# A change to a kernel

A Trainium2 kernel in raw Bass. Each change is traced through the code before it is run; then its result is given, and at the end why.

## The inputs

From the reference program:

~~~python
kernel_name = 'mk_rec_standalone_d1_rec_r8_8636de'
_drawn_inputs = setup_inputs
def setup_inputs(seed: int=0):
    np.random.seed(seed)
    _w = jnp.asarray
    def _rec_inputs():
        import jax
        import jax.numpy as jnp
        _rk = jax.random.key(seed)
        r_bottom_output = -0.000185639 + 0.999941 * jax.random.normal(jax.random.fold_in(_rk, 1), (2048, 27, 128), jnp.float32)
        return r_bottom_output
    r_bottom_output = _rec_inputs()
    def _L0_rec_setup():
        import jax, jax.numpy as jnp
        import numpy as np
        BATCH, NUM_INPUTS, EMB = (4096, 27, 128)
        TOP_SIZES = [1024, 1024, 512, 256, 1]
        INPUT_DIMS = NUM_INPUTS * (NUM_INPUTS - 1) // 2 + EMB + 1
        _TRIL_R, _TRIL_C = np.tril_indices(NUM_INPUTS, k=-1)
        key = jax.random.key(seed)
        ks = jax.random.split(key, 12)
        inp = {'bottom_output': jax.random.normal(ks[0], (BATCH, NUM_INPUTS, EMB), jnp.float32)}
        dims = [INPUT_DIMS] + TOP_SIZES
        for i in range(5):
            fan_in, fan_out = (dims[i], dims[i + 1])
            W = jax.random.normal(ks[1 + 2 * i], (fan_out, fan_in), jnp.float32) * np.sqrt(2.0 / (fan_in + fan_out))
            b = jax.random.normal(ks[2 + 2 * i], (fan_out,), jnp.float32) * np.sqrt(1.0 / fan_out)
            if i == 0:
                W = W.at[:, -1].set(0.0)
            inp[f'W{i}'] = W
            inp[f'b{i}'] = b
        return inp
    _L0_rec_all = _L0_rec_setup()
    _L0_rec_in = {k: v for k, v in _L0_rec_all.items() if k in ('W0', 'b0', 'W1', 'b1', 'W2', 'b2', 'W3', 'b3', 'W4', 'b4')}
    del _L0_rec_all
    return {'r_bottom_output': r_bottom_output, 'L0_rec_W0': _L0_rec_in['W0'], 'L0_rec_b0': _L0_rec_in['b0'], 'L0_rec_W1': _L0_rec_in['W1'], 'L0_rec_b1': _L0_rec_in['b1'], 'L0_rec_W2': _L0_rec_in['W2'], 'L0_rec_b2': _L0_rec_in['b2'], 'L0_rec_W3': _L0_rec_in['W3'], 'L0_rec_b3': _L0_rec_in['b3'], 'L0_rec_W4': _L0_rec_in['W4'], 'L0_rec_b4': _L0_rec_in['b4']}
def setup_inputs(seed=0):
    import zlib
    import numpy as np
    out = dict(_drawn_inputs(seed))
    spreads = {}
    factors = {'L0_rec_b0': 8.0, 'L0_rec_b1': 8.0, 'L0_rec_b2': 4.431}
    for name, (base, spread) in spreads.items():
        noise = np.random.default_rng([zlib.crc32(name.encode()), seed]).standard_normal(out[name].shape)
        drawn = base * np.exp(spread * noise) if base else spread * noise
        out[name] = jnp.asarray(drawn.astype(out[name].dtype))
    for name, factor in factors.items():
        out[name] = (out[name] * factor).astype(out[name].dtype)
    return out
~~~

## The kernel

This version passes the check below. Parts that the changes do not touch are left out, as marked.

~~~python
import numpy as np
import concourse.bass as bass
from concourse import mybir
from contextlib import ExitStack
BATCH, INPUTS, EMB = 2048, 27, 128
SIZES = [1024, 1024, 512, 256]
P = 128
CHUNK = 512
CHUNKS = BATCH // CHUNK
SUB = 128
SUBS = CHUNK // SUB
GROUP = 4
QUAD = P // GROUP
SLICE_GROUPS = 8
HALF_GROUPS = SLICE_GROUPS // 2
SCOLS = SLICE_GROUPS * GROUP * INPUTS
EVEN = INPUTS + INPUTS % 2
GCOLS = GROUP * EVEN
USED = (GROUP - 1) * QUAD + INPUTS
BANK = 512
SLICES_SUB = SUB // (GROUP * SLICE_GROUPS)
SLICES = SUBS * SLICES_SUB
HALVES = 2 * SLICES
# ... lines 24 to 27 left out
PAIR_SLOTS = sum(n * side * side for n, side in SQUARES + (CORNERS,)) + INPUTS * ENDS
PAIR_OPS = len(SQUARES) + 2
PAIR_TILES = 3
PAIRS_TILE = PAIR_SLOTS // PAIR_TILES
assert PAIR_SLOTS == PAIR_TILES * PAIRS_TILE and PAIRS_TILE < P
KT0 = 1 + PAIR_TILES
ZERO_ROW = PAIRS_TILE
XSLOTS = 4
# ... lines 36 to 41 stand in the diff
assert SIZES[0] == KT1 * P == KT3 * SIZES[3] == LOAD and MT1 % 2 == 0 and SLICES % XSLOTS == 0
def slot_pairs():
    slots = []
# ... lines 45 to 51 left out
def pair_features():
# ... lines 53 to 55 left out
    for n, (i, j) in enumerate(slot_pairs()):
        lo, hi = min(i, j), max(i, j)
# ... lines 58 to 63 left out
def rec_program(nc, x_t, x0_t, w0, w1, w2, w3, w4, biases, b4, out):
# ... lines 65 to 68 left out
    with ctx:
        def sb(name, shape, dt=f32):
            return ctx.enter_context(nc.sbuf_tensor(name, shape, dt))
        def sem(name):
            return ctx.enter_context(nc.semaphore(name))
        with nc.sbuf_tensor("w0raw", [P, KT0, SIZES[0]], f32) as w0raw, \
                nc.sbuf_tensor("w2raw", [P, KT2 * SIZES[2]], f32) as w2raw, \
                nc.sbuf_tensor("w3raw", [P, KT3 * SIZES[3]], f32) as w3raw:
            pass
        w0l, w2l = sb("w0l", [P, KT0, SIZES[0]], f32r), sb("w2l", [P, KT2 * SIZES[2]], f32r)
        w3l = sb("w3l", [P, KT3 * SIZES[3]], f32r)
        w0h, w2h = sb("w0h", [P, KT0, SIZES[0]], f32r), sb("w2h", [P, KT2 * SIZES[2]], f32r)
        w3h = sb("w3h", [P, KT3 * SIZES[3]], f32r)
        w1s = sb("w1s", [P, 2, 2, KT1 * P], f32r)
        w1_parts = nc.dram_tensor("w1_parts", [MT1, P, 2, KT1 * P], f32, kind="Internal").ap()
        w4raw = sb("w4raw", [P, MT3, 1])
        w4s = sb("w4s", [P, MT3, 2], f32r)
        stage = sb("stage", [P, 2, LOAD])
# ... lines 87 to 107 stand in the diff
        small_in = sem("small_in")
        w0_in = [sem(f"w0_in{n}") for n in range(W0_LOADS)]
        w2_in, w3_in = [sem(f"w2_in{n}") for n in range(W2_LOADS)], sem("w3_in")
        w_in = [sem(f"w_in{i}") for i in range(2)]
        x_in = [sem(f"x_in{i}") for i in range(XSLOTS)]
        x0_in = sem("x0_in")
        ident_zero, ident_done, zero_done = sem("ident_zero"), sem("ident_done"), sem("zero_done")
        table_in = sem("table_in")
        xpads_zero, pads_done = sem("xpads_zero"), sem("pads_done")
        w0_hi, w0_done = sem("w0_hi"), sem("w0_done")
        w1_hi, w1_done = sem("w1_hi"), sem("w1_done")
# ... lines 119 to 121 left out
        w1_in = [sem(f"w1_in{i}") for i in range(2)]
        w4_hi, w4_done = sem("w4_hi"), sem("w4_done")
        xpad_done = sem("xpad_done")
        xh_done, xl_done = sem("xh_done"), sem("xl_done")
        gram_done, grams_out, half_sums = sem("gram_done"), sem("grams_out"), sem("half_sums")
        turned_done, pairs_done = sem("turned_done"), sem("pairs_done")
        pairs_t, pairs_hi, pairs_lo = sem("pairs_t"), sem("pairs_hi"), sem("pairs_lo")
        dense_hi, dense_done = sem("dense_hi"), sem("dense_done")
        left_done, left_relu = sem("left_done"), sem("left_relu")
# ... lines 131 to 136 stand in the diff
                eng.wait_ge(s, value)
        def at_first(c):
# ... lines 139 to 144 stand in the diff
        def w2_part(buf, n):
            return buf[:, n * LOAD:(n + 1) * LOAD]
        def parts(g, p):
# ... lines 148 to 150 left out
        def refilled(c, m):
            return 16 * (MT1 // 2 * (c - 1) + m // 2 + 1)
        EARLY = 2
        def nth(c, layer, m, more=True):
            if layer == 0 and m < EARLY:
                return m if at_first(c) else TILES * c + (m - EARLY if m == 0 else m)
            first = {0: 0, 1: MT0, 2: MT0 + MT1, 3: MT0 + MT1 + MT2 + (1 if more else 0)}
            return TILES * c + first[layer] + m
        def slot(layer, m, more=True):
            return nth(0, layer, m, more) % 2 if (layer, m) != (0, 1) else 1
# ... lines 161 to 180 left out
        LEFT, RIGHT = slice(0, CHUNK // 2), slice(CHUNK // 2, CHUNK)
# ... lines 182 to 188 left out
        def columns(c):
            return RIGHT if at_first(c) else slice(0, CHUNK)
# ... lines 191 to 200 left out
        def first_grams(s):
            return grams2[:, :, :, :, :].rearrange("p a g t n -> p (a g t) n") if s % 2 else grams[:, :, :]
        block = ctx.enter_context(nc.Block())
# ... lines 204 to 209 stand in the diff
            half_at, turn_at = plans[c]
            step = 0
            def passed(steps):
                nonlocal step
                for step in range(step, step + steps):
                    if step in half_at:
                        on_half(half_at[step])
                    if step in turn_at:
                        on_turn(turn_at[step])
                    on_step(step)
                step += 1
            for m in range(EARLY, MT0):
                passed(KT0)
                on_tile(0, m)
            for m in range(MT1):
                passed(KT1)
                on_tile(1, m)
                if m:
                    passed(MT2)
                after_tile(m)
            passed(MT2)
        @block.sync
        def _(sp):
# ... lines 233 to 241 left out
            def load_x0(g):
                ge(sp, dense_done, g)
                sp.dma_start(x0raw[:, :], x0_t[g, :, :]).then_inc(x0_in, 16)
            def load_w1(m):
                if m >= 2:
                    sp.wait_ge(w1_done, m - 1)
                sp.dma_start(stage[:, m % 2, :], w1[m, :, :]).then_inc(w_in[m % 2], 16)
            def keep_w1(m):
                sp.wait_ge(w1_done, m + 1)
                sp.dma_start(w1_parts[m, :, :, :], w1s[:, m % 2, :, :].bitcast(f32)).then_inc(w1_kept[m % 2], 16)
            def refill_w1(c, m):
# ... lines 253 to 258 stand in the diff
                    sp.dma_start(bias[:, :], biases).then_inc(small_in, 16)
                    sp.dma_start(w4raw[:, :, :], w4).then_inc(small_in, 16)
                    sp.dma_start(bias4[:, :], b4.to_broadcast([P, 1])).then_inc(small_in, 16)
                if p in W0_AFTER:
                    n = W0_AFTER.index(p)
                    sp.dma_start(w0_piece(w0raw, n), w0_piece(w0.rearrange("k p m -> p k m"), n)).then_inc(w0_in[n], 16)
# ... lines 265 to 274 left out
            sp.dma_start(w3raw[:, :], w3).then_inc(w3_in, 16)
            load_x0(1)
            def body(c):
                more, later = c + 1 < CHUNKS, c + 2 < CHUNKS
                for m in range(2 if c else 0):
                    refill_w1(c, m)
                if c == 0:
                    x_before_keep = {0: (4, 5), 1: (6, 7, 8), 2: (9, 10), 3: (11, 12), 4: (13, 14), 5: (15,)}
# ... lines 283 to 289 stand in the diff
                        keep_w1(m)
                        if m + 2 < MT1:
                            load_w1(m + 2)
                    else:
                        if m + 2 < MT1:
                            refill_w1(c, m + 2)
                        for p in loads_at(m) if more else []:
                            load_x(c + 1, p)
                    if later and m == 3:
                        load_x0(c + 2)
                if later:
                    for p in range(XSLOTS):
# ... lines 302 to 310 stand in the diff
            pool.wait_ge(ident_zero, 1)
            pool.affine_select(out=ident[:, :], in_=ident[:, :], compare_op=ALU.not_equal, fill=1.0, base=0,
                               pattern=[[-1, P]], channel_multiplier=1).then_inc(ident_done, 1)
        @block.scalar
        def _(act):
            def grams_from_psum(g, h):
                n = HALVES * g + h
                act.wait_ge(gram_done, n + 1)
# ... lines 319 to 321 left out
                for q in range(GROUP):
# ... lines 323 to 325 left out
                    last = act.activation(grams2[rows, h // 2 % 2, at:at + HALF_GROUPS, :, :],
                                          src[:, :, :, q * EVEN:q * EVEN + INPUTS], ACT.Copy)
                last.then_inc(grams_out, 1)
            def first_from_psum(p):
# ... lines 330 to 334 left out
                for q in range(GROUP):
                    rows = slice(q * QUAD, (q + 1) * QUAD)
                    src = first_banks(p)[rows, :, 0:HALF_GROUPS * GROUP * INPUTS]
                    src = src.rearrange("p b (g c) -> p b g c", c=GROUP * INPUTS)
                    dst = first_grams(s)[rows, at:at + SLICE_GROUPS, :].rearrange("p (b g) n -> p b g n", b=2)
                    last = act.activation(dst, src[:, :, :, q * INPUTS:(q + 1) * INPUTS], ACT.Copy)
                last.then_inc(grams_out, 2)
            def pairs_hi_part(g, s, first=False):
                act.wait_ge(pairs_t, SUBS * g + s + 1)
# ... lines 344 to 354 stand in the diff
                act.wait_ge(left_done, m + 1)
                ge(act, left_split, m - 1)
                act.activation(act_out[:, m % 2, LEFT], work[:, m % 2, LEFT], ACT.Relu, bias=bias[:, m:m + 1])\
                   .then_inc(left_relu, 1)
            def w0_hi_part(n):
                act.wait_ge(w0_in[n], 16)
                act.activation(w0_piece(w0h, n), w0_piece(w0raw, n), ACT.Copy).then_inc(w0_hi, 1)
            def w2_hi_part(n):
                act.wait_ge(w2_in[n], 16)
                act.activation(w2_part(w2h, n), w2_part(w2raw, n), ACT.Copy).then_inc(w2_hi, 1)
            def w3_hi_part():
                act.wait_ge(w3_in, 16)
                act.activation(w3h[:, :], w3raw[:, :], ACT.Copy).then_inc(w3_hi, 1)
            def w1_hi_part(m):
                act.wait_ge(w_in[m % 2], kept(m))
                if m >= 2:
# ... lines 371 to 376 stand in the diff
            act.wait_ge(zero_done, 2)
            for p in range(SLICES):
                first_from_psum(p)
# ... lines 380 to 392 left out
            def body(c, more):
                def on_half(h):
                    if more:
                        grams_from_psum(c + 1, h)
                def on_turn(s):
# ... lines 398 to 424 stand in the diff
        def _(dve):
            for i in range(XSLOTS):
                dve.memset(xpad[:, 2 * i:2 * i + 2, :, INPUTS:], 0.0).then_inc(xpads_zero, 1)
            def input_parts(g, p):
                n = SLICES * g + p
                hi, lo = xs[:, p % XSLOTS, 0, :, 0:INPUTS], xs[:, p % XSLOTS, 1, :, 0:INPUTS]
                dve.wait_ge(x_in[p % XSLOTS], 16 * (SLICES // XSLOTS * g + p // XSLOTS + 1))
# ... lines 432 to 495 left out
            def pairs_lo_part(g, s, first=False):
                dve.wait_ge(pairs_hi, SUBS * g + s + 1)
                at = slice(s * SUB, (s + 1) * SUB)
                src = pair_bank(first)[0:PAIRS_TILE, 0:PAIR_TILES * SUB].rearrange("p (t b) -> p t b", b=SUB)
# ... lines 500 to 514 stand in the diff
                full, hi, lo = act_out[:, m % 2, LEFT], h1h[:, m, LEFT], h1l[:, m, LEFT]
                dve.wait_ge(left_relu, m + 1)
                dve.tensor_copy(hi, full).then_inc(left_hi, 1)
                dve.wait_ge(left_hi, m + 1)
                dve.tensor_tensor(lo, full, hi.bitcast(f32), ALU.subtract).then_inc(left_split, 1)
# ... lines 520 to 586 left out
            def body(c, more):
                def on_half(h):
                    if more:
                        half_point(c + 1, h)
                def on_turn(s):
                    if more:
                        pairs_lo_part(c + 1, s)
                def on_tile(layer, m):
                    if layer == 0:
                        split(c, 0, m, h1h[:, m, :], h1l[:, m, :])
                        if c and m == EARLY + 1:
                            answers(c - 1)
                        if c == 0 and m == MT0 - 1:
                            w1_lo_part(1)
                    else:
                        split(c, 1, m, h2h[:, m % 2, :], h2l[:, m % 2, :])
                def after_tile(m):
# ... lines 604 to 619 stand in the diff
                    input_parts(c + 2, 0)
                for m in range(MT3):
# ... lines 622 to 628 stand in the diff
                if not more:
                    answers(c)
            for m in range(EARLY):
                split(0, 0, m, h1h[:, m, :], h1l[:, m, :])
            for c in range(CHUNKS):
                body(c, c + 1 < CHUNKS)
        @block.tensor
        def _(pe):
            def product(dst, wh, wl, ah, al, start, stop):
                pe.matmul(dst, wl, ah, start=start, stop=False)
                pe.matmul(dst, wh, ah, start=False, stop=False)
                return pe.matmul(dst, wh, al, start=False, stop=stop)
# ... lines 641 to 649 left out
            def gram_half(g, h, turned_before):
# ... lines 651 to 654 left out
                for j in range(HALF_GROUPS):
                    k = h % 2 * HALF_GROUPS + j
                    four = slice(k * GROUP, (k + 1) * GROUP)
                    last = pe.matmul(gps[0:USED, j // 2, j % 2 * 2 * P:j % 2 * 2 * P + 2 * GCOLS],
                                     xs[:, p % XSLOTS, 0, four, :].rearrange("p b n -> p (b n)")[:, 0:USED],
                                     xs[:, p % XSLOTS, :, four, 0:EVEN], start=True, stop=True)
                last.then_inc(gram_done, 1)
            def transpose_pairs(g, s, halves_before, first=False):
                pe.wait_ge(pairs_done, PAIR_OPS * (SUBS * g + s + 1))
                if first:
                    ge(pe, pairs_lo, s)
                else:
                    pe.wait_ge(grams_out, HALVES * g + halves_before)
                for t in range(PAIR_TILES):
# ... lines 669 to 676 stand in the diff
                                   featH[rows, k, samples], featL[rows, k, samples], k == 0, k == KT0 - 1)
                    if k < KT0 - 1:
                        after_step()
                return last
            def layer0_left(m):
                if m == 0:
                    pe.wait_ge(grams_out, 2 * (SLICES - 1))
                    pe.wait_ge(dense_done, 1)
                    pe.wait_ge(pairs_lo, SUBS // 2)
# ... lines 686 to 692 stand in the diff
                    pe.wait_ge(pairs_lo, SUBS * (c + 1))
                if at_first(c) and m < EARLY:
# ... lines 695 to 701 stand in the diff
                        pe.wait_ge(w1_done, m + 1)
                    else:
                        pe.wait_ge(w1_in[m % 2], refilled(c, m))
                    pe.wait_ge(relu_done, nth(c, 1, m) - 1)
                if m == 0 and at_first(c):
                    pe.wait_ge(left_split, k + 1)
                if m == 0:
                    pe.wait_ge(split_done, nth(c, 0, max(k, EARLY)) + (k >= EARLY))
                cols = slice(k * P, (k + 1) * P)
                last = product(work[:, m % 2, :], w1s[:, m % 2, 0, cols], w1s[:, m % 2, 1, cols],
# ... lines 712 to 717 stand in the diff
                    pe.wait_ge(w2_done, k // 2 + 1)
                for m in range(MT2):
                    cols = slice(k * SIZES[2] + m * P, k * SIZES[2] + (m + 1) * P)
                    last = product(acc[:, m, :], w2h[:, cols], w2l[:, cols], h2h[:, k % 2, :], h2l[:, k % 2, :],
                                   k == 0, k == KT2 - 1)
                    if k == KT2 - 1:
                        last.then_inc(tile_done, 1)
                    after_step()
            def layer3(c, m):
                for k in range(KT3):
                    if m == 0:
                        pe.wait_ge(split_done, nth(c, 2, k) + 1)
                    cols = slice(k * SIZES[3] + m * P, k * SIZES[3] + (m + 1) * P)
                    last = product(acc[:, m, :], w3h[:, cols], w3l[:, cols], h1h[:, H3 + k, :], h1l[:, H3 + k, :],
# ... lines 732 to 756 left out
            def body(c, more):
                half_at, turn_at = plans[c]
                step = 0
                def after_step():
# ... lines 761 to 763 left out
                    if more and step in turn_at:
                        transpose_pairs(c + 1, turn_at[step], before(c, step)[0])
                    step += 1
                if c == 0:
                    pe.wait_ge(pads_done, XSLOTS)
                for m in range(EARLY, MT0):
                    layer0(c, m, after_step)
# ... lines 771 to 783 stand in the diff
                    pe.wait_ge(w3_done, 1)
                for m in range(MT3):
                    layer3(c, m)
                if more:
# ... lines 788 to 792 left out
def kernel(**inputs):
# ... lines 794 to 796 left out
    W = [np.ascontiguousarray(inputs[f"L0_rec_W{i}"]) for i in range(5)]
    b = [np.ascontiguousarray(inputs[f"L0_rec_b{i}"]) for i in range(5)]
    xs = x.reshape(GROUP, QUAD, CHUNKS * SUBS, INPUTS, EMB)
# ... lines 800 to 804 left out
    w1 = W[1].reshape(MT1, P, KT1, P).transpose(0, 3, 2, 1).reshape(MT1, P, KT1 * P)
# ... lines 806 to 811 left out
    def given(name, a):
        arrays[name] = np.ascontiguousarray(a)
        return nc.dram_tensor(name, arrays[name].shape, mybir.dt.from_np(a.dtype), kind="ExternalInput").ap()
# ... lines 815 to 820 left out
~~~

## The check

Each version is built for the chip and then run in the instruction-level simulator with its race detector on. The run must end, and the outputs must be finite and agree with the reference within bounds. A version can fail by a data race, a semaphore race, a deadlock, NaN or inf, wrong values, a read of memory that it has not written, or a refusal by the build. The simulator fills memory that was never written with NaN and refuses most reads of bytes that still belong to an earlier tile. The race detector takes semaphore waits and drains, with what follows from them, as order. Queue order serves between TensorE's matmuls and transposes, except in the row-tile case below; on another engine it does not order a compute instruction's write after an earlier compute instruction's read, whatever the distance. It also counts as data races, when nothing orders them, two engines on one PSUM bank and 32-partition quadrant, reads included; two matmuls from different row tiles of one tiling mode into one bank and quadrant; and two Pool instructions in which different Q7 cores both read or both write the same 16 partitions, the cores being counted from each operand's start partition. A wait on an engine's compute instruction covers its earlier compute instructions. Most reads of SBUF or PSUM bytes last written under another tensor's name are refused, padding included.

## Change 1, to the kernel above

~~~diff
--- before.py
+++ after.py
@@ -36,6 +36,15 @@
 KT1, KT2, KT3 = SIZES[0] // P, SIZES[1] // P, SIZES[2] // P
 MT0, MT1, MT2, MT3 = (s // P for s in SIZES)
 TILES = MT0 + MT1 + MT2 + MT3
+SETS = MT1 // 2
+HALF = CHUNK // 2
+KQ = KT1 // 2
+WQ = KQ * P
+L0_ORDER = [t for i in range(SETS) for t in (i, SETS + i)]
+L1_ORDER = [t for i in range(SETS) for t in (SETS + i, i)]
+BLOCKS = ("P1", "P5", "P6", "P2", "P7", "P4", "P3")
+SUMS = ("U2", "U4", "C11", "U3", "C22", "C21", "C12")
+READ_BY = {"P5": "C22", "P6": "U2", "P2": "C11", "P7": "U3", "P4": "C21", "P3": "C12"}
 LOAD = 1024
 W0_LOADS = KT0
 W2_LOADS = KT2 * SIZES[2] // LOAD
@@ -87,21 +96,35 @@
         bias = sb("bias", [P, MT0 + MT1 + MT2 + MT3])
         bias4 = sb("bias4", [P, 1])
         ident = sb("ident", [P, P])
+        with nc.sbuf_tensor("tf", [P, KQ, 4, HALF], f32) as tf:
+            pass
+        with nc.sbuf_tensor("tl", [P, KQ, 4, HALF], f32r) as tl, nc.sbuf_tensor("th", [P, KQ, 4, HALF], f32r) as th:
+            pass
         xraw = sb("xraw", [P, XSLOTS, SCOLS])
-        with nc.sbuf_tensor("xpad", [P, 2 * XSLOTS, SLICE_GROUPS * GROUP, QUAD], f32) as xpad:
-            pass
-        xs = sb("xs", [P, XSLOTS, 2, SLICE_GROUPS * GROUP, QUAD], f32r)
         x0raw = sb("x0raw", [P, CHUNK])
         grams2 = sb("grams2", [P, 2, SLICE_GROUPS, 2, INPUTS])
         grams = sb("grams", [P, SUB // GROUP, INPUTS])
         turned = sb("turned", [P, INPUTS, QUAD])
         pairs = sb("pairs", [P, PAIR_TILES * PAIRS_TILE])
+        under = XSLOTS * SCOLS + CHUNK + 2 * SLICE_GROUPS * 2 * INPUTS + SUB // GROUP * INPUTS + INPUTS * QUAD \
+            + PAIR_TILES * PAIRS_TILE
+        sb("t_rest", [P, 2 * KQ * 4 * HALF - under])
+        with nc.sbuf_tensor("sf", [P, 2, 4, WQ], f32) as sf:
+            pass
+        with nc.sbuf_tensor("sl", [P, 2, 4, WQ], f32r) as sl, nc.sbuf_tensor("sh", [P, 2, 4, WQ], f32r) as sh:
+            pass
+        with nc.sbuf_tensor("xpad", [P, 2 * XSLOTS, SLICE_GROUPS * GROUP, QUAD], f32) as xpad:
+            pass
+        xs = sb("xs", [P, XSLOTS, 2, SLICE_GROUPS * GROUP, QUAD], f32r)
         featH, featL = sb("featH", [P, KT0, CHUNK], f32r), sb("featL", [P, KT0, CHUNK], f32r)
         h1h, h1l = sb("h1h", [P, MT0, CHUNK], f32r), sb("h1l", [P, MT0, CHUNK], f32r)
         h2h, h2l = sb("h2h", [P, 2, CHUNK], f32r), sb("h2l", [P, 2, CHUNK], f32r)
         act_out = sb("act_out", [P, 2, CHUNK])
-        y = stage[0:1, :, :].rearrange("o a b -> o (a b)")
+        y = sb("y", [1, CHUNK])
         H3 = MT0 - MT2
+        LAST = CHUNKS - 1
+        P1_OUT, U2, U3, U4 = (w0raw[:, 0, n * HALF:(n + 1) * HALF] for n in range(4))
+        a22 = h1l[:, 0:KQ, HALF:].rearrange("p k (t c) -> p k t c", t=2)
         work = ctx.enter_context(nc.psum_tensor("work", [P, 2, BANK], f32))
         acc = ctx.enter_context(nc.psum_tensor("acc", [P, 4, BANK], f32))
         gps = ctx.enter_context(nc.psum_tensor("gps", [P, 2, BANK], f32))
@@ -131,6 +154,11 @@
         left_hi, left_split = sem("left_hi"), sem("left_split")
         tile_done, relu_done = sem("tile_done"), sem("relu_done")
         hi_done, split_done = sem("hi_done"), sem("split_done")
+        raw_in, a22_in = [sem(f"raw_in{i}") for i in range(2)], sem("a22_in")
+        s_sums, s_hi, s_lo = sem("s_sums"), sem("s_hi"), sem("s_lo")
+        b12_kept, t_sums, t_hi, t_lo = sem("b12_kept"), sem("t_sums"), sem("t_hi"), sem("t_lo")
+        late_hi = sem("late_hi")
+        block_done, copy_done, sum_done = sem("block_done"), sem("copy_done"), sem("sum_done")
         logits_done, y_done, out_done = sem("logits_done"), sem("y_done"), sem("out_done")
         def ge(eng, s, value):
             if not (isinstance(value, int) and value <= 0):
@@ -139,6 +167,22 @@
             return isinstance(c, int) and c == 0
         def by_sample(buf, p):
             return buf[:, p % XSLOTS, :].rearrange("p (b n) -> p b n", n=INPUTS)
+        def nth_block(i, name):
+            return len(BLOCKS) * i + BLOCKS.index(name) + 1
+        def nth_sum(i, name):
+            return len(SUMS) * i + SUMS.index(name) + 1
+        def place(i, name):
+            n = nth_block(i, name) - 1
+            bank = (gps[:, 0, :], work[:, 0, :], gps[:, 1, :], work[:, 1, :])[n % 4]
+            return bank[:, n // 4 % 2 * HALF:(n // 4 % 2 + 1) * HALF]
+        def tiles(c, layer, m, more=True):
+            return nth(c, layer, m, more) + 1 - (MT1 if c == LAST and layer >= 2 else 0)
+        def tile0(c, m):
+            return L0_ORDER[m] if c == LAST else m
+        def split_columns(c, layer, m):
+            if c == LAST and layer == 0 and m % 2 == 0:
+                return LEFT
+            return columns(c) if layer == 0 else slice(0, CHUNK)
         def w0_piece(buf, n):
             width = SIZES[0] // W0_LOADS
             return buf[:, :, n * width:(n + 1) * width]
@@ -204,6 +248,8 @@
         W1_AT = {38: 2, 50: 3, 62: 4, 74: 5, 86: 6, 98: 7}
         W2_AT = {34: 0, 54: 1, 78: 2, 102: 3}
         W3_AT = 106
+        S_SUM_AT = {107: 0, 108: 1, 109: 2, 110: 3}
+        S_PART_AT = {110: 0, 111: 1}
         assert all(L0_STEPS + KT1 + (KT1 + MT2) * (m - 2) < at < L0_STEPS + KT1 + (KT1 + MT2) * (m - 1) - MT2
                    for at, m in W1_AT.items())
         def interleave(c, on_half, on_turn, on_tile, after_tile, on_step=lambda step: None):
@@ -253,6 +299,28 @@
                 sp.wait_ge(w1_kept[m % 2], kept(m))
                 sp.wait_ge(tile_done, nth(c, 1, m - 2) + 1 if m >= 2 else nth(c - 1, 1, MT1 - 2 + m) + 1)
                 sp.dma_start(w1s[:, m % 2, :, :].bitcast(f32), w1_parts[m, :, :, :]).then_inc(w1_in[m % 2], 16)
+            def load_raw(i):
+                if i:
+                    sp.wait_ge(s_sums, 4 * i)
+                else:
+                    sp.wait_ge(w1_done, MT1)
+                for n, m in enumerate((i, SETS + i)):
+                    sp.dma_start(stage[:, n, :], w1[m, :, :]).then_inc(raw_in[n], 16)
+            def load_a22(i):
+                if i:
+                    sp.wait_ge(block_done, nth_block(i - 1, "P4"))
+                else:
+                    sp.wait_ge(tile_done, tiles(LAST - 1, 1, MT1 - 1))
+                for t in range(2):
+                    sp.dma_start(a22[:, :, t, :].bitcast(f32),
+                                 w1_parts[SETS + i, :, t, WQ:].rearrange("p (k c) -> p k c", k=KQ)).then_inc(a22_in, 16)
+            def refill_set(i):
+                sp.wait_ge(block_done, nth_block(i - 2, "P2"))
+                sp.dma_start(w1s[:, i % 2, :, :].bitcast(f32), w1_parts[i, :, :, :]).then_inc(w1_in[i % 2], 16)
+            def answer(c):
+                sp.wait_ge(y_done, c + 1)
+                sp.dma_start(out[:, c * SUBS:(c + 1) * SUBS].rearrange("(o p) s -> o p s", o=1),
+                             y[:, :].rearrange("o (p s) -> o p s", s=SUBS)).then_inc(out_done, 16)
             for p in range(SLICES):
                 load_x(0, p)
                 if p == SMALL_AFTER:
@@ -283,7 +351,21 @@
                 elif more:
                     for p in range(XSLOTS, 2 * XSLOTS + 2):
                         load_x(c + 1, p)
+                if c == LAST:
+                    load_a22(0)
+                    load_raw(1)
+                    answer(c - 1)
+                    for i in range(2, SETS):
+                        load_raw(i)
+                        refill_set(i)
+                        load_a22(i - 1)
+                    load_a22(SETS - 1)
+                    return
+                if c == LAST - 1:
+                    load_raw(0)
                 for m in range(MT1):
+                    if c and m == 2:
+                        answer(c - 1)
                     if c == 0:
                         for p in x_before_keep.get(m, ()):
                             load_x(c + 1, p)
@@ -302,9 +384,8 @@
                         load_x(c + 2, p)
             for c in range(CHUNKS):
                 body(c)
-            sp.wait_ge(y_done, CHUNKS)
-            sp.dma_start(out.rearrange("(o p) t -> o (p t)", o=1), y[:, :]).then_inc(out_done, 16)
-            sp.wait_ge(out_done, 16)
+            answer(LAST)
+            sp.wait_ge(out_done, 16 * CHUNKS)
         @block.gpsimd
         def _(pool):
             pool.memset(ident[:, :], 0.0).then_inc(ident_zero, 1)
@@ -344,11 +425,16 @@
                 dst = featH[0:PAIRS_TILE, 1:KT0, s * SUB:(s + 1) * SUB]
                 src = pair_bank(first)[0:PAIRS_TILE, 0:PAIR_TILES * SUB].rearrange("p (t b) -> p t b", b=SUB)
                 act.activation(dst, src, ACT.Copy).then_inc(pairs_hi, 1)
-            def relu(c, layer, m, bank, more=True):
-                n, row = nth(c, layer, m, more), [0, MT0, MT0 + MT1, MT0 + MT1 + MT2][layer] + m
-                act.wait_ge(tile_done, n + 1)
+            def relu(c, layer, m, bank, hi, more=True):
+                n = nth(c, layer, m, more)
+                row = tile0(c, m) if layer == 0 else [0, MT0, MT0 + MT1, MT0 + MT1 + MT2][layer] + m
+                act.wait_ge(tile_done, tiles(c, layer, m, more))
                 ge(act, split_done, n - 1)
-                cols = columns(c) if layer == 0 else slice(0, CHUNK)
+                if c == LAST and layer == 0:
+                    ge(act, t_sums, 4 * (m // 2))
+                cols, kept_cols = columns(c) if layer == 0 else slice(0, CHUNK), split_columns(c, layer, m)
+                act.activation(hi[:, kept_cols], bank[:, kept_cols], ACT.Relu, bias=bias[:, row:row + 1])\
+                   .then_inc(hi_done, 1)
                 act.activation(act_out[:, slot(layer, m, more), cols], bank[:, cols], ACT.Relu,
                                bias=bias[:, row:row + 1]).then_inc(relu_done, 1)
             def relu_left(m):
@@ -371,6 +457,30 @@
                     act.wait_ge(tile_done, nth(0, 1, m - 2) + 1)
                     act.wait_ge(w1_kept[m % 2], kept(m - 2))
                 act.activation(w1s[:, m % 2, 0, :], stage[:, m % 2, :], ACT.Copy).then_inc(w1_hi, 1)
+            def s_hi_part(i, n):
+                act.wait_ge(s_sums, 4 * i + 2 * n + 2)
+                two = slice(2 * n, 2 * n + 2)
+                act.activation(sh[:, i % 2, two, :], sf[:, i % 2, two, :], ACT.Copy).then_inc(s_hi, 1)
+            def t1_hi_part(k):
+                act.wait_ge(t_sums, 4 * k + 1)
+                act.activation(th[:, k, 0, :], tf[:, k, 1, :], ACT.Copy).then_inc(t_hi, 1)
+            def others_hi_part(k):
+                act.wait_ge(t_sums, 4 * k + 4)
+                act.activation(th[:, k, 1:4, :], tf[:, k, 1:4, :], ACT.Copy).then_inc(t_hi, 1)
+            def p1_out(i):
+                act.wait_ge(block_done, nth_block(i, "P1"))
+                if i:
+                    act.wait_ge(sum_done, nth_sum(i - 1, "C11"))
+                act.activation(P1_OUT, place(i, "P1"), ACT.Copy).then_inc(copy_done, 1)
+            def relu_set(pos):
+                row = MT0 + L1_ORDER[pos]
+                act.wait_ge(sum_done, nth_sum(pos // 2, "C12" if pos % 2 else "C21"))
+                if pos == MT1 - 1:
+                    act.wait_ge(block_done, len(BLOCKS) * SETS + 1)
+                full = act_out[:, slot(1, pos), :]
+                act.activation(h2h[:, pos % 2, :], full, ACT.Relu, bias=bias[:, row:row + 1]).then_inc(hi_done, 1)
+                act.wait_ge(hi_done, nth(LAST, 1, pos) + 1)
+                act.activation(full, full, ACT.Relu, bias=bias[:, row:row + 1]).then_inc(relu_done, 1)
             act.wait_ge(ident_done, 1)
             act.activation(act_out[:, 0, 0:1], ident[:, 0:1], ACT.Copy).then_inc(table_in, 1)
             act.wait_ge(table_in, 1)
@@ -398,27 +508,50 @@
                     if more:
                         pairs_hi_part(c + 1, s)
                 def on_tile(layer, m):
-                    relu(c, layer, m, work[:, m % 2, :])
+                    relu(c, layer, m, work[:, m % 2, :], h1h[:, tile0(c, m), :] if layer == 0 else h2h[:, m % 2, :])
                 def after_tile(m):
                     pass
                 def on_step(step):
+                    if c == LAST - 1 and step in S_PART_AT:
+                        s_hi_part(0, S_PART_AT[step])
                     if c == 0 and step in W1_AT:
                         w1_hi_part(W1_AT[step])
                     if c == 0 and step in W2_AT:
                         w2_hi_part(W2_AT[step])
                     if c == 0 and step == W3_AT:
                         w3_hi_part()
-                interleave(c, on_half, on_turn, on_tile, after_tile, on_step)
+                def last_layers():
+                    for m in range(EARLY, MT0):
+                        on_tile(0, m)
+                        if m % 2 == 0:
+                            t1_hi_part(m // 2)
+                        elif m < MT0 - 1:
+                            others_hi_part(m // 2)
+                    for i in range(SETS):
+                        p1_out(i)
+                        if i + 1 < SETS:
+                            s_hi_part(i + 1, 0)
+                            s_hi_part(i + 1, 1)
+                        relu_set(2 * i)
+                        relu_set(2 * i + 1)
+                if c < LAST:
+                    interleave(c, on_half, on_turn, on_tile, after_tile, on_step)
+                else:
+                    last_layers()
                 for m in range(MT2):
-                    relu(c, 2, m, acc[:, m, :])
+                    relu(c, 2, m, acc[:, m, :], h1h[:, H3 + m, :])
                 if more:
-                    relu(c + 1, 0, 0, work[:, 0, :])
+                    relu(c + 1, 0, 0, work[:, 0, :], h1h[:, 0, :])
+                if c + 1 == LAST:
+                    t1_hi_part(0)
                 for m in range(MT3):
-                    relu(c, 3, m, acc[:, m, :], more)
+                    relu(c, 3, m, acc[:, m, :], h2h[:, m, :], more)
                 if more:
-                    relu(c + 1, 0, 1, work[:, 1, :])
+                    relu(c + 1, 0, 1, work[:, 1, :], h1h[:, tile0(c + 1, 1), :])
+                if c + 1 == LAST:
+                    others_hi_part(0)
             for m in range(EARLY):
-                relu(0, 0, m, work[:, m, :])
+                relu(0, 0, m, work[:, m, :], h1h[:, m, :])
             for c in range(CHUNKS):
                 body(c, c + 1 < CHUNKS)
         @block.vector
@@ -500,15 +633,99 @@
                 dve.tensor_tensor(featL[0:PAIRS_TILE, 1:KT0, at], src, featH[0:PAIRS_TILE, 1:KT0, at].bitcast(f32),
                                   ALU.subtract).then_inc(pairs_lo, 1)
             def split(c, layer, m, hi, lo, more=True):
-                n, cols = nth(c, layer, m, more), columns(c) if layer == 0 else slice(0, CHUNK)
+                n, cols = nth(c, layer, m, more), split_columns(c, layer, m)
                 full, hi, lo = act_out[:, slot(layer, m, more), cols], hi[:, cols], lo[:, cols]
+                dve.wait_ge(hi_done, n + 1)
                 dve.wait_ge(relu_done, n + 1)
-                dve.tensor_copy(hi, full).then_inc(hi_done, 1)
-                dve.wait_ge(hi_done, n + 1)
                 dve.tensor_tensor(lo, full, hi.bitcast(f32), ALU.subtract).then_inc(split_done, 1)
+            def s_sum(i, n):
+                if n == 0:
+                    if i == 0:
+                        dve.wait_ge(gram_done, HALVES * CHUNKS)
+                    if i >= 2:
+                        dve.wait_ge(block_done, nth_block(i - 2, "P3"))
+                    for r in range(2):
+                        dve.wait_ge(raw_in[r], 16 * (i + 1))
+                ge(dve, s_sums, 4 * i + n)
+                a11, a12, a21, a22 = stage[:, 0, 0:WQ], stage[:, 0, WQ:], stage[:, 1, 0:WQ], stage[:, 1, WQ:]
+                s1, s2, s3, s4 = (sf[:, i % 2, j, :] for j in range(4))
+                dst, one, other, op = ((s1, a21, a22, ALU.add), (s2, s1, a11, ALU.subtract),
+                                       (s3, a11, a21, ALU.subtract), (s4, a12, s2, ALU.subtract))[n]
+                dve.tensor_tensor(dst, one, other, op).then_inc(s_sums, 1)
+            def s_lo_part(i, n):
+                dve.wait_ge(s_sums, 4 * i + 4)
+                dve.wait_ge(s_hi, 2 * i + n + 1)
+                two = slice(2 * n, 2 * n + 2)
+                dve.tensor_tensor(sl[:, i % 2, two, :], sf[:, i % 2, two, :], sh[:, i % 2, two, :].bitcast(f32),
+                                  ALU.subtract).then_inc(s_lo, 1)
+            def t_sum(k, n):
+                right, left = slice(HALF, CHUNK), slice(0, HALF)
+                b1, b2 = act_out[:, 0, :], act_out[:, 1, :]
+                t2, t3, t4 = (tf[:, k, j, :] for j in range(1, 4))
+                b12 = b1[:, right] if k else t3
+                dst, one, other = ((t2, b1[:, right], b1[:, left]), (t2, b2[:, right], t2),
+                                   (t4, b2[:, left], t2), (t3, b2[:, right], b12))[n]
+                ge(dve, t_sums, 4 * k + n)
+                dve.tensor_tensor(dst, one, other, ALU.subtract).then_inc(t_sums, 1)
+            def t1_lo_part(k):
+                dve.wait_ge(t_hi, 2 * k + 1)
+                dve.tensor_tensor(tl[:, k, 0, :], tf[:, k, 1, :], th[:, k, 0, :].bitcast(f32), ALU.subtract)\
+                   .then_inc(t_lo, 1)
+            def t_lo_part(k, which):
+                dve.tensor_tensor(tl[:, k, which, :], tf[:, k, which, :], th[:, k, which, :].bitcast(f32), ALU.subtract)\
+                   .then_inc(t_lo, 1)
+            def late_parts(k, n, count):
+                dve.tensor_copy(th[:, k, n, :], tf[:, k, n, :]).then_inc(late_hi, 1)
+                dve.wait_ge(late_hi, count)
+                t_lo_part(k, slice(n, n + 1))
+            def last_even(k):
+                if k == 0:
+                    dve.wait_ge(pairs_t, SUBS * CHUNKS)
+                dve.wait_ge(relu_done, nth(LAST, 0, 2 * k) + 1)
+                t_sum(k, 0)
+                if k == 0:
+                    dve.tensor_copy(tf[:, 0, 2, :], act_out[:, 0, HALF:]).then_inc(b12_kept, 1)
+                split(LAST, 0, 2 * k, h1h[:, k, :], h1l[:, k, :])
+                t1_lo_part(k)
+                if k:
+                    dve.wait_ge(t_hi, 2 * k)
+                    t_lo_part(k - 1, slice(1, 4))
+            def last_odd(k):
+                tile = KQ + k
+                dve.wait_ge(t_lo, (1, 2, 4, 6)[k])
+                dve.wait_ge(relu_done, nth(LAST, 0, 2 * k + 1) + 1)
+                if k == 0:
+                    dve.wait_ge(b12_kept, 1)
+                if k < KQ - 1:
+                    for n in range(1, 4):
+                        t_sum(k, n)
+                    split(LAST, 0, 2 * k + 1, h1h[:, tile, :], h1l[:, tile, :])
+                else:
+                    t_sum(k, 1)
+                    t_sum(k, 2)
+                    dve.wait_ge(t_sums, 4 * k + 3)
+                    late_parts(k, 1, 1)
+                    split(LAST, 0, 2 * k + 1, h1h[:, tile, :], h1l[:, tile, :])
+                    t_sum(k, 3)
+                    dve.wait_ge(t_sums, 4 * k + 4)
+                    late_parts(k, 2, 2)
+                    late_parts(k, 3, 3)
+            def set_sum(i, name):
+                first, second = act_out[:, 1, :], act_out[:, 0, :]
+                left, right = slice(0, HALF), slice(HALF, CHUNK)
+                dst, block, part = {"U2": (U2, "P6", P1_OUT), "U4": (U4, "P5", U2), "C11": (first[:, left], "P2", P1_OUT),
+                                    "U3": (U3, "P7", U2), "C22": (second[:, right], "P5", U3),
+                                    "C21": (second[:, left], "P4", U3), "C12": (first[:, right], "P3", U4)}[name]
+                dve.wait_ge(block_done, nth_block(i, block))
+                if name == "U2":
+                    dve.wait_ge(copy_done, i + 1)
+                else:
+                    dve.wait_ge(sum_done, nth_sum(i, name) - 1)
+                dve.tensor_tensor(dst, place(i, block), part, ALU.add).then_inc(sum_done, 1)
             def answers(c):
                 dve.wait_ge(logits_done, c + 1)
-                dst = y[:, :].rearrange("o (p t) -> o t p", t=CHUNKS * SUBS)[:, c * SUBS:(c + 1) * SUBS, :]
+                ge(dve, out_done, 16 * c)
+                dst = y[:, :].rearrange("o (p s) -> o s p", s=SUBS)
                 dve.tensor_scalar(dst, acc[0:1, 3, :].rearrange("o (s p) -> o s p", p=SUB), bias4[0:1, 0:1], None,
                                   ALU.add).then_inc(y_done, 1)
             def split_left(m):
@@ -604,16 +821,53 @@
                     if more and m == 2:
                         dense_parts(c + 1)
                 def on_step(step):
+                    if c == LAST - 1 and step in S_SUM_AT:
+                        s_sum(0, S_SUM_AT[step])
+                    if c == LAST - 1 and step in S_PART_AT:
+                        s_lo_part(0, S_PART_AT[step])
                     if c == 0 and step in W1_AT:
                         w1_lo_part(W1_AT[step])
                     if c == 0 and step in W2_AT:
                         w2_lo_part(W2_AT[step])
                     if c == 0 and step == W3_AT:
                         w3_lo_part()
-                interleave(c, on_half, on_turn, on_tile, after_tile, on_step)
+                def last_layers():
+                    for k in range(1, KQ):
+                        last_even(k)
+                        if k == 2:
+                            answers(c - 1)
+                            s_sum(1, 0)
+                            s_sum(1, 1)
+                        if k == KQ - 1:
+                            s_sum(1, 2)
+                            s_sum(1, 3)
+                        last_odd(k)
+                    for i in range(SETS):
+                        if 1 <= i < SETS - 1:
+                            for n in range(4):
+                                s_sum(i + 1, n)
+                        if i + 1 < SETS:
+                            s_lo_part(i + 1, 0)
+                        set_sum(i, "U2")
+                        set_sum(i, "U4")
+                        if i + 1 < SETS:
+                            s_lo_part(i + 1, 1)
+                        set_sum(i, "C11")
+                        set_sum(i, "U3")
+                        set_sum(i, "C22")
+                        set_sum(i, "C21")
+                        split(c, 1, 2 * i, h2h[:, 0, :], h2l[:, 0, :])
+                        set_sum(i, "C12")
+                        split(c, 1, 2 * i + 1, h2h[:, 1, :], h2l[:, 1, :])
+                if c < LAST:
+                    interleave(c, on_half, on_turn, on_tile, after_tile, on_step)
+                else:
+                    last_layers()
                 for m in range(MT2):
                     split(c, 2, m, h1h[:, H3 + m, :], h1l[:, H3 + m, :])
-                if more:
+                if c + 1 == LAST:
+                    last_even(0)
+                elif more:
                     split(c + 1, 0, 0, h1h[:, 0, :], h1l[:, 0, :])
                 later = c + 2 < CHUNKS
                 if later:
@@ -622,7 +876,9 @@
                     split(c, 3, m, h2h[:, m, :], h2l[:, m, :], more)
                 if later:
                     input_parts(c + 2, 1)
-                if more:
+                if c + 1 == LAST:
+                    last_odd(0)
+                elif more:
                     split(c + 1, 0, 1, h1h[:, 1, :], h1l[:, 1, :])
                 if later:
                     input_parts(c + 2, 2)
@@ -669,8 +925,8 @@
                     last = pe.transpose(pair_bank(first)[0:PAIRS_TILE, t * SUB:(t + 1) * SUB],
                                         pairs[:, t * PAIRS_TILE:(t + 1) * PAIRS_TILE], ident[:, :])
                 last.then_inc(pairs_t, 1)
-            def layer0_products(m, samples, after_step=lambda: None):
-                cols = slice(m * P, (m + 1) * P)
+            def layer0_products(m, tile, samples, after_step=lambda: None):
+                cols = slice(tile * P, (tile + 1) * P)
                 for k in range(KT0):
                     rows = slice(0, P if k == 0 else PAIRS_TILE if k < KT0 - 1 else ZERO_ROW + 1)
                     last = product(work[:, m % 2, samples], w0h[rows, k, cols], w0l[rows, k, cols],
@@ -686,7 +942,7 @@
                 if m % (MT0 // W0_LOADS) == 0:
                     pe.wait_ge(w0_done, m // (MT0 // W0_LOADS) + 1)
                 ge(pe, left_relu, m - 1)
-                layer0_products(m, LEFT).then_inc(left_done, 1)
+                layer0_products(m, m, LEFT).then_inc(left_done, 1)
             def layer0(c, m, after_step=lambda: None):
                 if m == 0:
                     pe.wait_ge(dense_done, c + 1)
@@ -695,7 +951,7 @@
                     pe.wait_ge(left_relu, MT0 - 1 + m)
                 if m >= EARLY:
                     pe.wait_ge(relu_done, nth(c, 0, m) - 1)
-                layer0_products(m, columns(c), after_step).then_inc(tile_done, 1)
+                layer0_products(m, tile0(c, m), columns(c), after_step).then_inc(tile_done, 1)
             def layer1(c, m, k):
                 if k == 0:
                     if at_first(c):
@@ -712,6 +968,85 @@
                                h1h[:, k, :], h1l[:, k, :], k == 0, k == KT1 - 1)
                 if k == KT1 - 1:
                     last.then_inc(tile_done, 1)
+            def block(i, name, weights, moving):
+                n = nth_block(i, name) - 9
+                if n >= 0:
+                    old, reader = n // len(BLOCKS), BLOCKS[n % len(BLOCKS)]
+                    if reader == "P1":
+                        pe.wait_ge(copy_done, old + 1)
+                    else:
+                        pe.wait_ge(sum_done, nth_sum(old, READ_BY[reader]))
+                for k in range(KQ):
+                    last = product(place(i, name), *weights(k), *moving(k), k == 0, k == KQ - 1)
+                last.then_inc(block_done, 1)
+            def of_w1(i, first):
+                return lambda k: (w1s[:, i % 2, 0, first + k * P:first + (k + 1) * P],
+                                  w1s[:, i % 2, 1, first + k * P:first + (k + 1) * P])
+            def of_a22(k):
+                return a22[:, k, 0, :], a22[:, k, 1, :]
+            def of_s(i, n):
+                return lambda k: (sh[:, i % 2, n, k * P:(k + 1) * P], sl[:, i % 2, n, k * P:(k + 1) * P])
+            def of_h1(first, cols):
+                return lambda k: (h1h[:, first + k, cols], h1l[:, first + k, cols])
+            def of_t(n):
+                return lambda k: (th[:, k, n, :], tl[:, k, n, :])
+            def p1(i):
+                pe.wait_ge(w1_in[i % 2], refilled(LAST, i))
+                if i == 0:
+                    pe.wait_ge(split_done, nth(LAST, 0, MT0 - 2) + 1)
+                block(i, "P1", of_w1(i, 0), of_h1(0, slice(0, HALF)))
+            def p5(i):
+                pe.wait_ge(s_lo, 2 * i + 1)
+                if i == 0:
+                    pe.wait_ge(t_lo, 6)
+                block(i, "P5", of_s(i, 0), of_t(0))
+            def p6(i):
+                if i == 0:
+                    pe.wait_ge(t_lo, 8)
+                block(i, "P6", of_s(i, 1), of_t(1))
+            def p2(i):
+                if i == 0:
+                    pe.wait_ge(relu_done, nth(LAST, 0, MT0 - 1) + 1)
+                    pe.wait_ge(split_done, nth(LAST, 0, MT0 - 1) + 1)
+                block(i, "P2", of_w1(i, WQ), of_h1(KQ, slice(0, HALF)))
+            def p7(i):
+                pe.wait_ge(s_lo, 2 * i + 2)
+                if i == 0:
+                    pe.wait_ge(t_lo, 9)
+                block(i, "P7", of_s(i, 2), of_t(2))
+            def p4(i):
+                pe.wait_ge(a22_in, 32 * (i + 1))
+                if i == 0:
+                    pe.wait_ge(t_lo, 10)
+                block(i, "P4", of_a22, of_t(3))
+            def p3(i):
+                block(i, "P3", of_s(i, 3), of_h1(KQ, slice(HALF, CHUNK)))
+            def layer2_last(pos):
+                k = L1_ORDER[pos]
+                pe.wait_ge(split_done, nth(LAST, 1, pos) + 1)
+                for m in range(MT2):
+                    cols = slice(k * SIZES[2] + m * P, k * SIZES[2] + (m + 1) * P)
+                    last = product(acc[:, m, :], w2h[:, cols], w2l[:, cols], h2h[:, pos % 2, :], h2l[:, pos % 2, :],
+                                   pos == 0, pos == KT2 - 1)
+                    if pos == KT2 - 1:
+                        last.then_inc(tile_done, 1)
+                if pos == KT2 - 3:
+                    last.then_inc(block_done, 1)
+            def layers_last():
+                for i in range(SETS):
+                    p1(i)
+                    p5(i)
+                    if i:
+                        layer2_last(2 * i - 2)
+                    p6(i)
+                    p2(i)
+                    if 0 < i < SETS - 1:
+                        layer2_last(2 * i - 1)
+                    p7(i)
+                    p4(i)
+                    p3(i)
+                for pos in range(KT2 - 3, KT2):
+                    layer2_last(pos)
             def layer2(c, k, after_step):
                 pe.wait_ge(split_done, nth(c, 1, k) + 1)
                 if c == 0 and k % 2 == 0:
@@ -771,13 +1106,16 @@
                     after_step()
                     if c and m == EARLY:
                         layer4(c - 1, True)
-                for m in range(MT1):
+                for m in range(MT1 if c < LAST else 0):
                     for k in range(KT1):
                         layer1(c, m, k)
                         after_step()
                     if m:
                         layer2(c, m - 1, after_step)
-                layer2(c, KT2 - 1, after_step)
+                if c < LAST:
+                    layer2(c, KT2 - 1, after_step)
+                else:
+                    layers_last()
                 if more:
                     layer0(c + 1, 0)
                 if c == 0:
~~~

### Trace

1. Hunks in order.
 - Constants: `SETS`=4, `HALF`=256, `KQ`=4, `WQ`=512; L0_ORDER = 0,4,1,5,2,6,3,7; L1_ORDER = 4,0,5,1,6,2,7,3; seven blocks and seven sums per set.
 - Allocations: `tf/tl/th` lie under xraw..pairs plus `t_rest`; `sf/sl/sh` lie under xpad/xs; `y` gets its own bytes; P1_OUT/U2/U3/U4 lie on w0raw; `a22` lies on the right columns of h1l tiles 0..3.
 - New semaphores, and the helpers `place`, `tiles`, `tile0`, `split_columns`.
 - S steps 107..111.
 - SP: `load_raw`, `load_a22`, `refill_set`, and an output DMA per chunk.
 - ACT: `relu` now writes the high part itself; the T and S high parts, `p1_out` and `relu_set` are new.
 - DVE: `split` loses its copy; S, T and set sums are new; `answers` reuses y.
 - PE: `layer0_products` takes a tile; seven blocks and `layer2_last` replace layer1/layer2 in chunk 3.

2. Space, in bytes per partition. w0, w2, T, S and h1 are 32768 each = 163840. w3, stage and h2 are 8192 each = 24576. w1s and feat are 16384 each = 32768. act_out is 4096, y 2048, small tensors 628. The sum is 227956, against 229376 active. The old total was already about 220.9 KB, above the 208 KiB left when the DMA scratch is reserved, so that reserve cannot be in force here. It fits with at most about 1.4 KB to spare, less padding and any reserve that is left.

3. Algebra. S1=A21+A22, S2=S1-A11, S3=A11-A21, S4=A12-S2. tf slot 1 holds B12-B11 and then T2=B22-T1; slot 3 is B21-T2; slot 2 is B22-B12. C21=U3+A22(B21-T2), C22=U3+P5, C12=U4+P3, C11=P1+P2. These are the Winograd sums with the sign folded in, so the values agree.

4. Does the high-part write on ACT lose a wait? `relu` waits on `tile_done` and `ge(act, split_done, n - 1)`, then writes `hi`. For layer 1, m reuses h2h[m%2]; PE issued layer2(m-2) before layer1(m), and a wait on the latter covers the former. For chunk 3, m=1 writes h1h tile 4, which layer 3 of chunk 2 reads. Its `tile_done` value is 68, after layer 3's 66 and 67, so those reads are finished.

5. T overlay. `last_even(0)` has `dve.wait_ge(pairs_t, SUBS * CHUNKS)`, so the pair path of every chunk is finished before tf is written. t_lo counts: t1 of k=0 gives 1; k=1 gives 2, then 3; k=2 gives 4, 5; k=3 gives 6, 7; the late parts give 8, 9, 10. The waits (1,2,4,6) and P5's 6, P6's 8, P7's 9, P4's 10 match. Each tl slot replaces tf only after the high copy and the tf readers.

6. b12: act_out[0] is overwritten by layer 3's m=1 (n=66), which waits for split_done 65. Split index 64 is issued after the `b12_kept` copy, so the kept copy is sound.

7. S overlay. `s_sum(0,0)` waits for all gram_done; i>=2 waits for P3(i-2). Set 3's raw load waits for s_sums 12. `s_lo_part` waits for four sums before overwriting sf slot 1, which S4 reads. The half-step plan is left out, so where step 107 sits against the last gram is not decided here.

8. SP order in chunk 3, after `refill_w1` for m = 0 and 1: a22(0), raw(1), answer(2), then raw(2), set(2), a22(1), raw(3), set(3), a22(2), a22(3). raw(2) needs s_sums 8, produced in `last_layers` at k=2 and 3; a22(1) needs P4(0), which needs only a22_in 32. No cycle appears. `answers` waits for out_done 16*c before rewriting y.

9. h2 slots in the last chunk. pos 6 follows layer2_last(4); pos 7 waits for block_done 29, the extra increment of layer2_last(5). Set sums chain on `sum_done`, so act_out and the U buffers are ordered. `p1_out(i)` waits for C11(i-1) before rewriting P1_OUT.

10. PSUM placement. `place` takes n zero-based: the bank is (gps0, work0, gps1, work1)[n % 4] and the half is n//4 % 2. Set 0 gives P1 gps0 left, P5 work0 left, P6 gps1 left, P2 work1 left, P7 gps0 right, P4 work0 right, P3 gps1 right. Set 1's P1 (n=7) is work1 right. A half is 256 fp32, and the bank is 2 KiB, so P1 and P7 share one bank.

11. Is P7(0) ordered after the read of P1(0)? `block` computes `n = nth_block(i, name) - 9`; for P7(0) that is 5-9 = -4, so there is no reader wait. The guard covers only the block eight places back, which had the same half, and never the one four places back in the same bank. P1's reader is ACT: `act.activation(P1_OUT, place(i, "P1"), ACT.Copy).then_inc(copy_done, 1)`, released by block_done 1.

12. Could another wait close it? Between P1(0) and P7(0), PE waits for s_lo 1, t_lo 6, t_lo 8, relu_done and split_done of layer 0's last tile, s_lo 2 and t_lo 9. The DVE increments behind these come from `last_layers` before `set_sum(0, "U2")`, the first DVE instruction to wait on `copy_done`; the relu_done increment precedes `p1_out(0)` on ACT. PE's first `copy_done` wait is P5(1), n=8. P7(0)'s write to gps bank 0 and ACT's read of gps bank 0 therefore have no order between them, on all four quadrants.

13. The same gap repeats. P4(0) writes work0 right while DVE reads P5(0) in work0 for U4 and later C22. P3(0) writes gps1 while U2 reads P6. P1(1) writes work1 while C11 reads P2. For C22, the read of P5(0) waits for U3, which needs P7, so P4(0) or P3(0) is naturally running then. That makes a real overlap likely, not merely a missing edge.

14. The Trainium skill's PSUM page says that two engines on one bank and quadrant collide even at disjoint columns, and that PSUM must be guarded by bank × quadrant rather than by address. Half-bank rotation does not separate the engines.

15. Weighing. The arithmetic, overlays and counts hold where printed. The PSUM conflict is present on every schedule from set 0 on, because no semaphore orders P7(0) against `p1_out(0)`, nor P4(0) against the reads of P5(0). The forecast is a data race through a bank conflict. The left-out step plan is a lesser risk.

Verdict before the run: it fails with a data race (chance of passing: 8 in 100).

### Result

The version failed with a data race.

~~~text
PsumBankConflict: PSUM bank conflict (core 0): PE WRITE(gps) and the earlier Activation READ(gps) both use PSUM bank 6, partitions 0-31, and nothing orders them: the earlier instruction is Activation instruction #649 and engine PE is only synchronized with Activation instructions through #648.
Prior Instruction I-1354 : ACT Activation wait:S[block_done]>=1 out=[dt.float32@w0raw_set:[[4096, 128], [1, 256]]] in=[dt.float32@gps_set:[[1024, 128], [1, 256]], 0, 1, 0] func=ActivationFunctionType.Copy  update:S[copy_done]++1
Current Instruction I-5246 :  PE Matmult wait:S[t_lo]>=9 out=[dt.float32@gps_set+256:[[1024, 128], [1, 256]]] in=[dt.float32r@th_set+512:[[4096, 128], [1, 256]], dt.float32r@sl_set+1024:[[4096, 128], [1, 128]]] start_tensor_calc=True stop_tensor_calc=False tile_size=(128, 128) tile_position=(0, 0) 
~~~

## Trying a fix

Steps 10 to 12 found it: I-1354 is `p1_out(0)` reading gps bank 6, and I-5246 is P7(0) writing its other half after `t_lo` 9. The `- 9` in `block` looks eight blocks back; `- 5` guards the bank everywhere, including step 13's cases.

~~~diff
--- before.py
+++ after.py
@@ -970,5 +970,5 @@
                     last.then_inc(tile_done, 1)
             def block(i, name, weights, moving):
-                n = nth_block(i, name) - 9
+                n = nth_block(i, name) - 5
                 if n >= 0:
                     old, reader = n // len(BLOCKS), BLOCKS[n % len(BLOCKS)]
~~~

Every block now waits for the last reader of the block four places back; older readers follow through that block's own wait. P5's last reader is C22. It needs P7 but not P4, so P4 can wait for it. P2(1) waits for C12(0), which needs only P3(0), C21(0) and its relu and split, so no cycle appears. The remaining risk is a hidden fault in the step plan or the overlays. Chance of passing: 77 in 100.

The patched version passed the check.

The run confirms that one changed number clears the bank conflict and that the longer waits do not deadlock; the patched version was not run on a chip. It is a cure: each added wait stands before a write to a bank that another engine reads. It gives up overlap between the halves of a bank, so P4 waits for C22.

"Every block now waits" and "guards the bank everywhere" are too wide: under `if n >= 0`, the first four blocks of set 0 get no such wait and rely on the earlier ones.

## Why change 1 failed

The deciding rule comes from the message and from the Trainium skill's PSUM page: two engines must not be on one bank and quadrant at once, even at disjoint columns.

Before the change a layer 1 tile filled a work bank, and `pe.wait_ge(relu_done, nth(c, 1, m) - 1)` released the whole bank before its next tile. The new look-back followed the column half instead.

On a chip an overlap raises PSUM_COLLISION and reads return wrong data, by the same page. Whether this pair overlaps in time is not run, but nothing prevents it.

The trace in hindsight. The forecast was right, and steps 10 to 12 decided it.

Step 8 is false in "P4(0), which needs only a22_in 32": `p4` also waits for `t_lo` 10 in set 0. Step 12 is false in "The DVE increments behind these come from `last_layers`": `s_lo` 1 and 2 come from `S_PART_AT` steps in chunk 2. Step 13's "P4(0) or P3(0)" supports an overlap with the read of P5(0) only for P4(0): P5(0) is in work bank 0, and P3(0) writes gps bank 1.

None of these changes the outcome. The pairs that step 13 lists stand, and the patched version orders them. Step 7 left the hidden step plan open, and the passing run shows no fault there. The build settles step 2's space doubt.

To carry over. When PSUM blocks are packed two to a bank and rotated, check that each TensorE write is ordered after the other engine's last read anywhere in that bank and quadrant, rather than just the last user of the same columns.
